# Gated causal cross-attention and feed-forward layer with scaled weights

A Trainium2 kernel in raw Bass, and a series of changes to it. Each change is traced through the code, then its result is given.

The kernel handles two batch rows per block, and in body n the attention of block n overlaps the feed-forward of block n − 1. The tensor engine does the matmuls and transposes into eight PSUM banks: two `work` banks, `pT_bank`, two `pv` banks and three `ffn` banks used in rotation. The scalar engine does Exp, Tanh, Gelu and copies, the vector engine does masking, normalisation and residuals, `gpsimd` builds the block-diagonal keys and the first feed-forward layer's low parts, and `sync` loads and stores. Block 0 also transposes the feed-forward weights through the `ffn` banks into `W` and tests whether any has low bits set, which chooses between an F32R and an F32 feed-forward path. Ordering between engines comes from hand-counted semaphores, and in the loops the awaited values are functions of the block number.

## The inputs

The reference program's inputs, by name, type and shape:

~~~text
x: float32 [64, 128, 256]
ctx_1024: float32 [64, 128, 256]
g_xattn: float32 [1]
g_ffn: float32 [1]
L0_xattn_Wq: float32 [16, 256, 16]
L0_xattn_Wk: float32 [16, 256, 16]
L0_xattn_Wv: float32 [16, 256, 16]
L0_xattn_Wo: float32 [256, 256]
L0_xattn_bo: float32 [256]
L0_ffn_w1_w: float32 [1024, 256]
L0_ffn_w1_s: float32 [1024]
L0_ffn_w2_w: float32 [1024, 256]
L0_ffn_w2_s: float32 [1024]
L0_ffn_h1_w: float32 [1024, 1024]
L0_ffn_h1_s: float32 [1024]
L0_ffn_h2_w: float32 [1024, 1024]
L0_ffn_h2_s: float32 [1024]
L0_ffn_w3_w: float32 [256, 1024]
L0_ffn_w3_s: float32 [256]
~~~

## The kernel

This version passes the check below.

~~~python
from contextlib import ExitStack
import concourse.bass as bass
from concourse import mybir
ALU = mybir.AluOpType
ACT = mybir.ActivationFunctionType
F32 = mybir.dt.float32
F32R = mybir.dt.float32r
I32 = mybir.dt.int32
AX_X = mybir.AxisListType.X
P = 128
ROWS = 2
TOK = ROWS * P
BANK = 512
LOW_BITS = 0xFFF
MASKED = -1e9
EPS = 1e-5
G_ORDER = [("To", 0), ("L2", 0), ("To", 1), ("O", 0), ("L2", 1), ("O", 1), ("N2", 0), ("L2", 2), ("X2", 0),
           ("N2", 1), ("L2", 3), ("X2", 1), ("x", 0), ("L3", 0), ("c", 0), ("L3", 1), ("Q", 0), ("L3", 2),
           ("K", 0), ("L3", 3), ("V", 0), ("V", 1), ("L4", 0), ("L4", 1)]
FFN_KINDS = ("L2", "L3", "L4")
HEAD_KINDS = ("x", "c", "Q", "K", "V")
WORK_STEPS = [s for s in G_ORDER if s[0] not in FFN_KINDS and s[0] != "N2"]
HEAD_STEPS = [s for s in WORK_STEPS if s[0] in HEAD_KINDS]
WORK_TAIL = len(WORK_STEPS) - len(HEAD_STEPS)
def program(nc, x, ctx_in, g_xattn, g_ffn, Wq, Wk, Wv, Wo, bo, w1, s1, w2, s2, h1, h1s, h2, h2s, w3, w3s, out):
    B, S, E = x.shape
    H, _, D = Wq.shape
    F = w1.shape[0]
    BLOCKS = B // ROWS
    KE = E // P
    KF = F // P
    NQ = ROWS * H // 4
    QROW = H // 4
    HPT = P // D
    SCALE = 1.0 / float(D) ** 0.5
    PAIRS = KF // 2
    assert S == P and H * D == E and KE == 2 and KF == NQ == 8 and QROW == 2 * KE
    W1_AT, W2_AT, H1_AT = 0, KE * F, 2 * KE * F
    H2_AT, W3_AT = H1_AT + KF * F, H1_AT + 2 * KF * F
    W_COLS = W3_AT + KF * E
    CHUNK = 4 * BANK
    chunks = []
    for w, at in ((w1, W1_AT), (w2, W2_AT)):
        chunks.append((w.rearrange("(o p) e -> p o e", p=P),
                       [([(4 * q + r, kt * P) for r in range(4)], at + kt * F + 4 * q * P)
                        for q in range(2) for kt in range(KE)]))
    for w, at in ((h1, H1_AT), (h2, H2_AT)):
        for q in range(2):
            for c in range(2):
                src = w[q * BANK:(q + 1) * BANK, c * BANK:(c + 1) * BANK].rearrange("(o p) e -> p o e", p=P)
                chunks.append((src, [([(r, k * P) for r in range(4)], at + (4 * c + k) * F + 4 * q * P)
                                     for k in range(4)]))
    chunks.append((w3.rearrange("(o p) e -> p o e", p=P),
                   [([(0, kt * P), (1, kt * P), (0, (kt + 1) * P), (1, (kt + 1) * P)], W3_AT + kt * E)
                    for kt in range(0, KF, 2)]))
    CHUNKS = len(chunks)
    groups = [(c, tiles, at) for c, (_, gs) in enumerate(chunks) for tiles, at in gs]
    GROUPS = len(groups)
    SLOTS = NQ + 3
    assert CHUNKS == SLOTS
    with ExitStack() as ctx:
        def sb(name, shape, dt=F32):
            return ctx.enter_context(nc.sbuf_tensor(name, shape, dt))
        def bank(name):
            return ctx.enter_context(nc.psum_tensor(name, [P, BANK], F32))
        def sem(name):
            return ctx.enter_context(nc.semaphore(name))
        W = sb("W", [P, W_COLS], F32R)
        wq = sb("wq", [P, KE, E])
        wk = sb("wk", [P, KE, E])
        wv = sb("wv", [P, KE, E])
        wo_nat = sb("wo_nat", [P, KE, E])
        woT = sb("woT", [P, KE, E])
        ident = sb("ident", [P, P])
        causal = sb("causal", [P, 4, P])
        headmask = sb("headmask", [P, HPT])
        bo_tg = sb("bo_tg", [P, E])
        s3_tg = sb("s3_tg", [P, E])
        gates_in = sb("gates_in", [P, 2])
        gates = sb("gates", [P, 2])
        s1_col = sb("s1_col", [P, KF])
        s2_col = sb("s2_col", [P, KF])
        half_s1 = sb("half_s1", [P, KF])
        half_s12 = sb("half_s12", [P, KF])
        h1s_col = sb("h1s_col", [P, KF])
        h2s_col = sb("h2s_col", [P, KF])
        minus_half = sb("minus_half", [P, ROWS])
        ones = sb("ones", [P, 1])
        low_max = sb("low_max", [P, CHUNKS], I32)
        low_all = sb("low_all", [P, 1], I32)
        inexact = sb("inexact", [P, 1])
        flag = sb("flag", [1, 1], I32)
        x_in = sb("x_in", [P, ROWS, E])
        c_in = sb("c_in", [P, ROWS, E])
        stats = sb("stats", [P, ROWS, 6])
        moments = sb("moments", [P, ROWS, 2])
        var_eps = sb("var_eps", [P, ROWS])
        rstd = sb("rstd", [P, ROWS])
        xn = sb("xn", [P, ROWS, E])
        xres = sb("xres", [P, ROWS, E])
        xT = sb("xT", [P, KE, TOK])
        cT = sb("cT", [P, KE, TOK])
        qT = sb("qT", [P, KE, TOK])
        kT = sb("kT", [P, KE, TOK])
        KSLOTS = 2
        kbd = sb("kbd", [P, KSLOTS, HPT, P])
        v1 = sb("v1", [P, ROWS, H, D + 1])
        PSLOTS = 4
        probs = sb("probs", [P, PSLOTS, 4, P])
        negmax = sb("negmax", [P, PSLOTS, 4])
        pT = sb("pT", [P, 2, 4, P])
        rden = sb("rden", [P, ROWS, H])
        heads = sb("heads", [P, ROWS, E])
        oT = sb("oT", [P, KE, TOK])
        x1 = sb("x1", [P, ROWS, E])
        x1_prev = sb("x1_prev", [P, ROWS, E])
        stats2 = sb("stats2", [P, ROWS, 6])
        moments2 = sb("moments2", [P, ROWS, 2])
        var_eps2 = sb("var_eps2", [P, ROWS])
        rstd2 = sb("rstd2", [P, ROWS])
        x2n = sb("x2n", [P, ROWS, E])
        wait_holder = sb("wait_holder", [P, 1])
        x2T_hi = sb("x2T_hi", [P, KE, TOK], F32R)
        x2T_lo = sb("x2T_lo", [P, KE, TOK], F32R)
        full = sb("full", [P, 4, TOK])
        y = sb("y", [P, ROWS, E])
        with nc.sbuf_tensor("wnat", [P, 2, CHUNK], F32) as wnat, \
                nc.sbuf_tensor("wstage", [P, 4, BANK], F32) as wstage, \
                nc.sbuf_tensor("wlow", [P, CHUNK], I32) as wlow:
            pass
        ha_hi = sb("ha_hi", [P, KF, TOK], F32R)
        ha_lo = sb("ha_lo", [P, KF, TOK], F32R)
        hb_hi = sb("hb_hi", [P, KF, TOK], F32R)
        hb_lo = sb("hb_lo", [P, KF, TOK], F32R)
        work = [bank("work0"), bank("work1")]
        pT_bank = bank("pT_bank")
        pv = [bank("pv0"), bank("pv1")]
        ffn = [bank("ffn0"), bank("ffn1"), bank("ffn2")]
        attn_w_in = sem("attn_w_in")
        wo_in = sem("wo_in")
        scales_in = sem("scales_in")
        gates_loaded = sem("gates_loaded")
        pool_const = sem("pool_const")
        gates_ready = sem("gates_ready")
        dve_const = sem("dve_const")
        chunk_in = [sem("chunk_in0"), sem("chunk_in1")]
        chunk_tested = sem("chunk_tested")
        low_ready = sem("low_ready")
        flag_steps = sem("flag_steps")
        wT_ready = sem("wT_ready")
        wT_copied = sem("wT_copied")
        stage_saved = [sem(f"stage_saved{i}") for i in range(4)]
        flag_sum = sem("flag_sum")
        flag_ready = sem("flag_ready")
        x_loaded = sem("x_loaded")
        c_loaded = sem("c_loaded")
        stats_ready = sem("stats_ready")
        moments_ready = sem("moments_ready")
        var_ready = sem("var_ready")
        rstd_ready = sem("rstd_ready")
        xn_ready = sem("xn_ready")
        xres_ready = sem("xres_ready")
        xT_ready, xT_copied = sem("xT_ready"), sem("xT_copied")
        cT_ready, cT_copied = sem("cT_ready"), sem("cT_copied")
        q_ready, q_copied = sem("q_ready"), sem("q_copied")
        k_ready, k_copied = sem("k_ready"), sem("k_copied")
        v_ready, v_copied = sem("v_ready"), sem("v_copied")
        kbd_ready = sem("kbd_ready")
        scores_ready = sem("scores_ready")
        masked_ready = sem("masked_ready")
        max_ready = sem("max_ready")
        probs_ready = sem("probs_ready")
        pT_ready, pT_copied = sem("pT_ready"), sem("pT_copied")
        pv_ready = sem("pv_ready")
        rden_ready = sem("rden_ready")
        heads_ready = sem("heads_ready")
        oT_ready, oT_copied = sem("oT_ready"), sem("oT_copied")
        o_ready = sem("o_ready")
        x1_ready = sem("x1_ready")
        stats2_ready = sem("stats2_ready")
        moments2_ready = sem("moments2_ready")
        var2_ready = sem("var2_ready")
        rstd2_ready = sem("rstd2_ready")
        x2n_ready = sem("x2n_ready")
        x2T_ready, x2hi_ready, x2lo_ready = sem("x2T_ready"), sem("x2hi_ready"), sem("x2lo_ready")
        x1_moved = sem("x1_moved")
        l1_ready, tanh_ready = sem("l1_ready"), sem("tanh_ready")
        silu_ready = sem("silu_ready")
        l1_full, l1_hi, l1_lo = sem("l1_full"), sem("l1_hi"), sem("l1_lo")
        l2_ready, l2_hi, l2_lo = sem("l2_ready"), sem("l2_hi"), sem("l2_lo")
        l3_ready, l3_hi, l3_lo = sem("l3_ready"), sem("l3_hi"), sem("l3_lo")
        l4_ready = sem("l4_ready")
        y_scaled, y_ready = sem("y_scaled"), sem("y_ready")
        y_stored = sem("y_stored")
        block = ctx.enter_context(nc.Block())
        def wait(eng, s, value):
            if not isinstance(value, int) or value > 0:
                eng.wait_ge(s, value)
        def quad_bank(t):
            return t % 2
        def step_bank(step):
            return WORK_STEPS.index(step) % 2
        def step_read_out(eng, n, step):
            kind, k = step
            s, per, more = {"To": (oT_copied, ROWS, k + 1), "O": (x1_ready, ROWS, k + 1),
                            "X2": (x2lo_ready, ROWS, k + 1), "x": (xT_copied, 1, 2), "c": (cT_copied, 1, 2),
                            "Q": (q_copied, 1, 2), "K": (k_copied, 1, 2), "V": (v_copied, ROWS, ROWS + k + 1)}[kind]
            wait(eng, s, per * n + more)
        def before_quad(eng, n, t):
            if t >= 2:
                wait(eng, masked_ready, NQ * n + (t - 1))
            else:
                step_read_out(eng, n - 1, WORK_STEPS[t - 2])
        def before_step(eng, n, step):
            i = WORK_STEPS.index(step)
            if isinstance(n, int) and n < 0 and i < WORK_TAIL + 2:
                return
            if i >= 2:
                step_read_out(eng, n, WORK_STEPS[i - 2])
            else:
                wait(eng, masked_ready, NQ * n + (NQ - 1 + i))
        FFN_USES = KF + 2 * PAIRS + ROWS
        assert FFN_USES % 3 == 0 and (GROUPS + 1) % 3 == 0
        L2_USE, L3_USE, L4_USE = KF, KF + PAIRS, KF + 2 * PAIRS
        def ffn_bank(u):
            return u % 3
        def before_ffn(eng, j, u):
            u -= 3
            if u < 0:
                j, u = j - 1, u + FFN_USES
            if u < L2_USE:
                wait(eng, l1_full, KF * j + (u + 1))
            elif u < L3_USE:
                wait(eng, l2_hi, 4 * PAIRS * j + 4 * (u - L2_USE + 1))
            elif u < L4_USE:
                wait(eng, l3_hi, 4 * PAIRS * j + 4 * (u - L3_USE + 1))
            else:
                wait(eng, y_scaled, ROWS * j + ROWS)
        @block.sync
        def _(sp):
            def load(n):
                wait(sp, xn_ready, ROWS * n)
                wait(sp, xres_ready, n)
                sp.dma_start(x_in[:], x[bass.ds(n * ROWS, ROWS)].rearrange("b p e -> p b e")).then_inc(x_loaded, 16)
                wait(sp, cT_ready, n)
                sp.dma_start(c_in[:], ctx_in[bass.ds(n * ROWS, ROWS)].rearrange("b p e -> p b e"))\
                    .then_inc(c_loaded, 16)
            def store(j):
                wait(sp, y_ready, ROWS * j + ROWS)
                sp.dma_start(out[bass.ds(j * ROWS, ROWS)].rearrange("b p e -> p b e"), y[:]).then_inc(y_stored, 16)
            load(0)
            for w, t in ((Wq, wq), (Wk, wk), (Wv, wv)):
                for kt in range(KE):
                    sp.dma_start(t[:, kt, :].rearrange("p (h d) -> p h d", h=H),
                                 w[:, kt * P:(kt + 1) * P, :].rearrange("h e d -> e h d")).then_inc(attn_w_in, 16)
            for c, (src, _) in enumerate(chunks):
                if c >= 2:
                    wait(sp, wT_ready, 4 * (c - 1) + 1)
                    wait(sp, chunk_tested, c - 1)
                sp.dma_start(wnat[:, c % 2, :].rearrange("p (o e) -> p o e", o=src.shape[1]), src)\
                    .then_inc(chunk_in[c % 2], 16)
            load(1)
            with sp.Fori(1, BLOCKS - 1) as n:
                load(n + 1)
                store(n - 1)
            store(BLOCKS - 2)
            store(BLOCKS - 1)
            sp.wait_ge(y_stored, 16 * BLOCKS)
        @block.gpsimd
        def _(pool):
            pool.memset(ident[:], 0.0).then_inc(pool_const, 1)
            pool.memset(causal[:], 0.0).then_inc(pool_const, 1)
            pool.memset(headmask[:], 1.0).then_inc(pool_const, 1)
            pool.memset(minus_half[:], -0.5).then_inc(pool_const, 1)
            pool.memset(ones[:], 1.0).then_inc(pool_const, 1)
            pool.memset(v1[:], 1.0).then_inc(pool_const, 1)
            pool.wait_ge(pool_const, 6)
            pool.affine_select(out=ident[:], in_=ident[:], compare_op=ALU.not_equal, fill=1.0, base=0,
                               pattern=[[-1, P]], channel_multiplier=1).then_inc(pool_const, 1)
            pool.affine_select(out=causal[:], in_=causal[:], compare_op=ALU.is_ge, fill=MASKED, base=0,
                               pattern=[[0, 4], [-1, P]], channel_multiplier=1).then_inc(pool_const, 1)
            pool.affine_select(out=headmask[:], in_=headmask[:], compare_op=ALU.is_ge, fill=0.0, base=0,
                               pattern=[[-D, HPT]], channel_multiplier=1).then_inc(pool_const, 1)
            pool.wait_ge(pool_const, 9)
            pool.affine_select(out=headmask[:], in_=headmask[:], compare_op=ALU.is_ge, fill=0.0, base=D - 1,
                               pattern=[[D, HPT]], channel_multiplier=-1).then_inc(pool_const, 1)
            pool.wait_ge(pool_const, 10)
            pool.wait_ge(dve_const, 4)
            def make_kbd(n, i):
                if i == 0:
                    wait(pool, k_copied, n + 1)
                wait(pool, scores_ready, n * NQ + 2 * (i - KSLOTS) + 2)
                row, kt = i // KE, i % KE
                pool.tensor_tensor(kbd[:, i % KSLOTS],
                                   kT[:, kt, row * P:(row + 1) * P].unsqueeze(1).broadcast_to([P, HPT, P]),
                                   headmask[:].unsqueeze(2).broadcast_to([P, HPT, P]), ALU.mult)\
                    .then_inc(kbd_ready, 1)
            def head(n):
                wait(pool, x_loaded, 16 * n + 16)
                wait(pool, x1_ready, ROWS * n)
                pool.tensor_tensor(xres[:], x_in[:], bo_tg[:].unsqueeze(1).broadcast_to([P, ROWS, E]), ALU.add)\
                    .then_inc(xres_ready, 1)
            def head_rstd(n):
                wait(pool, var_ready, n + 1)
                pool.tensor_tensor(rstd[:], var_eps[:], minus_half[:], ALU.pow).then_inc(rstd_ready, 1)
            def body(n, ffn_on=True, attn=True, next_head=True):
                j = n - 1
                for t in range(SLOTS):
                    if attn and t in (2, 4):
                        make_kbd(n, t // 2 + 1)
                    if ffn_on and 1 <= t <= NQ:
                        m = t - 1
                        wait(pool, l1_hi, j * KF + m + 1)
                        pool.tensor_tensor(ha_lo[:, m], full[:, m % 4], ha_hi[:, m], ALU.subtract)\
                            .then_inc(l1_lo, 1)
                for kind, k in G_ORDER:
                    if kind == "N2" and attn:
                        wait(pool, var2_ready, n * ROWS + k + 1)
                        pool.tensor_tensor(rstd2[:, k:k + 1], var_eps2[:, k:k + 1], minus_half[:, 0:1], ALU.pow)\
                            .then_inc(rstd2_ready, 1)
                    if kind == "N2" and k == 0 and next_head:
                        head_rstd(n + 1)
                        head(n + 1)
                    if kind == "K" and next_head:
                        make_kbd(n + 1, 0)
                        make_kbd(n + 1, 1)
            head_rstd(0)
            head(0)
            make_kbd(0, 0)
            make_kbd(0, 1)
            body(0, ffn_on=False)
            with pool.Fori(1, BLOCKS - 1) as n:
                body(n)
            body(BLOCKS - 1, next_head=False)
            body(BLOCKS, attn=False, next_head=False)
        @block.vector
        def _(dve):
            dve.wait_ge(scales_in, 6 * 16)
            dve.tensor_scalar(half_s1[:], s1_col[:], 0.5, None, ALU.mult).then_inc(dve_const, 1)
            dve.wait_ge(dve_const, 1)
            dve.tensor_tensor(half_s12[:], half_s1[:], s2_col[:], ALU.mult).then_inc(dve_const, 1)
            dve.wait_ge(gates_ready, 1)
            dve.tensor_scalar(bo_tg[:], bo_tg[:], gates[:, 0:1], None, ALU.mult).then_inc(dve_const, 1)
            dve.tensor_scalar(s3_tg[:], s3_tg[:], gates[:, 1:2], None, ALU.mult).then_inc(dve_const, 1)
            dve.wait_ge(pool_const, 10)
            def hold_wait():
                dve.memset(wait_holder[:], 0.0)
            def head_stats(n):
                wait(dve, x_loaded, 16 * n + 16)
                for b in range(ROWS):
                    dve.bn_stats(stats[:, b], x_in[:, b]).then_inc(stats_ready, 1)
                wait(dve, stats_ready, ROWS * n + ROWS)
                hold_wait()
                for b in range(ROWS):
                    dve.bn_aggr(moments[:, b], stats[:, b]).then_inc(moments_ready, 1)
                wait(dve, moments_ready, ROWS * n + ROWS)
                dve.tensor_scalar(var_eps[:], moments[:, :, 1], EPS, None, ALU.add).then_inc(var_ready, 1)
            def head_norm(n):
                wait(dve, rstd_ready, n + 1)
                wait(dve, xT_ready, n)
                for b in range(ROWS):
                    dve.tensor_scalar(xn[:, b], x_in[:, b], moments[:, b, 0:1], rstd[:, b:b + 1],
                                      ALU.subtract, ALU.mult).then_inc(xn_ready, 1)
            def keys(n):
                use = step_bank(("K", 0))
                wait(dve, k_ready, n + 1)
                wait(dve, kbd_ready, 2 * ROWS * n)
                dve.tensor_copy(kT[:], work[use][:].rearrange("p (m t) -> p m t", m=KE))\
                    .then_inc(k_copied, 1)
            def values(n, b):
                use = step_bank(("V", b))
                wait(dve, v_ready, ROWS * n + b + 1)
                wait(dve, pv_ready, NQ * n)
                dve.tensor_copy(v1[:, b, :, 0:D], work[use][:, 0:E].rearrange("p (h d) -> p h d", h=H))\
                    .then_inc(v_copied, 1)
            def mask_and_max(n, t):
                use = quad_bank(t)
                slot = t % PSLOTS
                wait(dve, scores_ready, n * NQ + t + 1)
                wait(dve, pT_ready, n * NQ + (t - PSLOTS + 1))
                dve.scalar_tensor_tensor(probs[:, slot], work[use][:].rearrange("p (h t) -> p h t", h=4), SCALE,
                                         causal[:], ALU.mult, ALU.add)\
                    .then_inc(masked_ready, 1)
                wait(dve, masked_ready, n * NQ + t + 1)
                dve.tensor_reduce(negmax[:, slot], probs[:, slot], AX_X, ALU.max, negate=True).then_inc(max_ready, 1)
            def normalise(n, b):
                o = pv[b][:, 0:H * (D + 1)].rearrange("p (h d) -> p h d", h=H)
                wait(dve, pv_ready, n * NQ + (b + 1) * QROW)
                dve.reciprocal(rden[:, b], o[:, :, D]).then_inc(rden_ready, 1)
                wait(dve, rden_ready, n * ROWS + b + 1)
                wait(dve, oT_ready, (n - 1) * ROWS + b + 1)
                dve.tensor_tensor(heads[:, b].rearrange("p (h d) -> p h d", h=H), o[:, :, 0:D],
                                  rden[:, b].unsqueeze(2).broadcast_to([P, H, D]), ALU.mult)\
                    .then_inc(heads_ready, 1)
            def l1_gate(j, m):
                use = ffn_bank(m)
                u, v = ffn[use][:, 0:TOK], ffn[use][:, TOK:2 * TOK]
                f = full[:, m % 4]
                wait(dve, tanh_ready, j * KF + m + 1)
                dve.scalar_tensor_tensor(f, f, 1.0, u, ALU.add, ALU.mult).then_inc(silu_ready, 1)
                wait(dve, silu_ready, j * KF + m + 1)
                dve.scalar_tensor_tensor(f, v, half_s12[:, m:m + 1], f, ALU.mult, ALU.mult)\
                    .then_inc(l1_full, 1)
                wait(dve, l1_full, j * KF + m + 1)
                wait(dve, l4_ready, ROWS * j)
                dve.tensor_copy(ha_hi[:, m], f).then_inc(l1_hi, 1)
            def lows(j, p, hi_sem, hi, lo, lo_sem):
                wait(dve, hi_sem, (j * PAIRS + p + 1) * 4)
                f = full[:, 2 * (p % 2):2 * (p % 2) + 2]
                dve.tensor_tensor(lo[:, 2 * p:2 * p + 2], f, hi[:, 2 * p:2 * p + 2], ALU.subtract)\
                    .then_inc(lo_sem, 1)
            def body(n, ffn_on=True, attn=True, next_head=True, weights=False):
                j = n - 1
                for t in range(SLOTS):
                    if attn and t < NQ:
                        mask_and_max(n, t)
                    if ffn_on and 1 <= t <= NQ:
                        l1_gate(j, t - 1)
                    if attn and t == QROW + 3:
                        normalise(n, 0)
                    if ffn_on and t == NQ + 1:
                        wait(dve, y_ready, ROWS * j)
                        wait(dve, x2n_ready, ROWS * j + ROWS)
                        dve.tensor_copy(x1_prev[:], x1[:]).then_inc(x1_moved, 1)
                    if weights:
                        dve.wait_ge(chunk_in[t % 2], 16 * (t // 2 + 1))
                        wait(dve, chunk_tested, t)
                        dve.tensor_scalar(wlow[:], wnat[:, t % 2].bitcast(I32), LOW_BITS, None, ALU.bitwise_and)\
                            .then_inc(low_ready, 1)
                        dve.wait_ge(low_ready, t + 1)
                        dve.tensor_reduce(low_max[:, t:t + 1], wlow[:], AX_X, ALU.max).then_inc(chunk_tested, 1)
                if attn:
                    normalise(n, 1)
                if weights:
                    dve.wait_ge(chunk_tested, CHUNKS)
                    dve.tensor_reduce(low_all[:], low_max[:], AX_X, ALU.max).then_inc(flag_steps, 1)
                    dve.wait_ge(flag_steps, 1)
                    dve.tensor_scalar(inexact[:], low_all[:], 1.0, None, ALU.min).then_inc(flag_steps, 1)
                if next_head:
                    head_stats(n + 1)
                for kind, k in G_ORDER:
                    if kind == "L2" and ffn_on:
                        lows(j, k, l2_hi, hb_hi, hb_lo, l2_lo)
                    if kind == "L3" and ffn_on:
                        lows(j, k, l3_hi, ha_hi, ha_lo, l3_lo)
                    if kind == "L4" and ffn_on:
                        use = ffn_bank(L4_USE + k)
                        wait(dve, l4_ready, ROWS * j + k + 1)
                        wait(dve, y_stored, 16 * j)
                        dve.tensor_tensor(y[:, k], ffn[use][:, 0:E], s3_tg[:], ALU.mult)\
                            .then_inc(y_scaled, 1)
                        wait(dve, y_scaled, ROWS * j + k + 1)
                        dve.tensor_tensor(y[:, k], y[:, k], x1_prev[:, k], ALU.add).then_inc(y_ready, 1)
                    if kind == "O" and attn:
                        use = step_bank((kind, k))
                        wait(dve, o_ready, n * ROWS + k + 1)
                        wait(dve, xres_ready, n + 1)
                        wait(dve, x1_moved, n)
                        dve.scalar_tensor_tensor(x1[:, k], work[use][:, 0:E], gates[:, 0:1], xres[:, k],
                                                 ALU.mult, ALU.add).then_inc(x1_ready, 1)
                        wait(dve, x1_ready, n * ROWS + k + 1)
                        dve.bn_stats(stats2[:, k], x1[:, k]).then_inc(stats2_ready, 1)
                        wait(dve, stats2_ready, n * ROWS + k + 1)
                        hold_wait()
                        dve.bn_aggr(moments2[:, k], stats2[:, k]).then_inc(moments2_ready, 1)
                        wait(dve, moments2_ready, n * ROWS + k + 1)
                        dve.tensor_scalar(var_eps2[:, k:k + 1], moments2[:, k, 1:2], EPS, None, ALU.add)\
                            .then_inc(var2_ready, 1)
                    if kind == "N2" and attn:
                        wait(dve, rstd2_ready, n * ROWS + k + 1)
                        wait(dve, x2T_ready, (n - 1) * ROWS + k + 1)
                        dve.tensor_scalar(x2n[:, k], x1[:, k], moments2[:, k, 0:1], rstd2[:, k:k + 1],
                                          ALU.subtract, ALU.mult).then_inc(x2n_ready, 1)
                        if k == 1 and next_head:
                            head_norm(n + 1)
                    if kind == "X2" and attn:
                        use = step_bank((kind, k))
                        wait(dve, x2hi_ready, n * ROWS + k + 1)
                        dve.tensor_tensor(x2T_lo[:, :, k * P:(k + 1) * P],
                                          work[use][:, 0:E].rearrange("p (m t) -> p m t", m=KE),
                                          x2T_hi[:, :, k * P:(k + 1) * P], ALU.subtract)\
                            .then_inc(x2lo_ready, 1)
                    if kind == "K" and next_head:
                        keys(n + 1)
                    if kind == "V" and next_head:
                        values(n + 1, k)
            head_stats(0)
            head_norm(0)
            keys(0)
            for b in range(ROWS):
                values(0, b)
            body(0, ffn_on=False, weights=True)
            dve.wait_ge(flag_sum, 1)
            dve.tensor_copy(flag[:], pT_bank[0:1, 0:1]).then_inc(flag_ready, 1)
            with dve.Fori(1, BLOCKS - 1) as n:
                body(n)
            body(BLOCKS - 1, next_head=False)
            body(BLOCKS, attn=False, next_head=False)
        @block.scalar
        def _(act):
            act.dma_start(gates_in[:, 0:1], g_xattn.rearrange("(a n) -> a n", a=1).partition_broadcast(P))\
                .then_inc(gates_loaded, 16)
            act.dma_start(gates_in[:, 1:2], g_ffn.rearrange("(a n) -> a n", a=1).partition_broadcast(P))\
                .then_inc(gates_loaded, 16)
            act.dma_start(bo_tg[:], bo.rearrange("(a n) -> a n", a=1).partition_broadcast(P))\
                .then_inc(scales_in, 16)
            act.dma_start(s3_tg[:], w3s.rearrange("(a n) -> a n", a=1).partition_broadcast(P))\
                .then_inc(scales_in, 16)
            for s, t in ((s1, s1_col), (s2, s2_col), (h1s, h1s_col), (h2s, h2s_col)):
                act.dma_start(t[:], s.rearrange("(m p) -> p m", p=P), allow_slow_non_contiguous=True).then_inc(scales_in, 16)
            act.dma_start(wo_nat[:], Wo.rearrange("(o p) e -> p o e", p=P)).then_inc(wo_in, 16)
            act.wait_ge(gates_loaded, 32)
            act.activation(gates[:], gates_in[:], ACT.Tanh).then_inc(gates_ready, 1)
            act.wait_ge(scales_in, 6 * 16)
            def copy_wT(g):
                act.wait_ge(wT_ready, g + 1)
                if g == 0:
                    dst = woT[:].rearrange("p k e -> p (k e)")
                else:
                    s = (g - 1) % 4
                    if g > 4:
                        act.wait_ge(stage_saved[s], 16 * ((g - 1) // 4))
                    dst = wstage[:, s]
                act.activation(dst, ffn[g % 3][:], ACT.Copy).then_inc(wT_copied, 1)
            def save_wT(g):
                _, _, at = groups[g - 1]
                act.wait_ge(wT_copied, g + 1)
                act.dma_start(W[:, at:at + BANK].bitcast(F32), wstage[:, (g - 1) % 4])\
                    .then_inc(stage_saved[(g - 1) % 4], 16)
            def head_step(n, kind):
                use = step_bank((kind, 0))
                src = work[use][:].rearrange("p (m t) -> p m t", m=KE)
                if kind == "x":
                    wait(act, xT_ready, n + 1)
                    wait(act, q_ready, n)
                    act.activation(xT[:], src, ACT.Copy).then_inc(xT_copied, 1)
                if kind == "c":
                    wait(act, cT_ready, n + 1)
                    wait(act, v_ready, ROWS * n)
                    act.activation(cT[:], src, ACT.Copy).then_inc(cT_copied, 1)
                if kind == "Q":
                    wait(act, q_ready, n + 1)
                    wait(act, scores_ready, NQ * n)
                    act.activation(qT[:], src, ACT.Copy).then_inc(q_copied, 1)
            def exps(n, t):
                slot = t % PSLOTS
                wait(act, max_ready, n * NQ + t + 1)
                for h in range(4):
                    last = act.activation(probs[:, slot, h], probs[:, slot, h], ACT.Exp,
                                          bias=negmax[:, slot, h:h + 1])
                last.then_inc(probs_ready, 1)
            def copy_pT(n, t):
                wait(act, pT_ready, n * NQ + t + 1)
                wait(act, pv_ready, n * NQ + (t - 1))
                act.activation(pT[:, t % 2], pT_bank[:].rearrange("p (h t) -> p h t", h=4), ACT.Copy)\
                    .then_inc(pT_copied, 1)
            def gelus(j, p, first_use, ready, scales, hi, hi_sem):
                use = ffn_bank(first_use + p)
                wait(act, ready, j * PAIRS + p + 1)
                for r in range(2):
                    m = 2 * p + r
                    src = ffn[use][:, r * TOK:(r + 1) * TOK]
                    act.activation(full[:, 2 * (p % 2) + r], src, ACT.Gelu, scale=scales[:, m:m + 1])\
                        .then_inc(hi_sem, 1)
                    act.activation(hi[:, m], src, ACT.Gelu, scale=scales[:, m:m + 1]).then_inc(hi_sem, 1)
            def body(n, ffn_on=True, attn=True, next_head=True, weights=False):
                j = n - 1
                for t in range(SLOTS):
                    if attn and 1 <= t <= NQ:
                        exps(n, t - 1)
                    if ffn_on and t < NQ:
                        use = ffn_bank(t)
                        wait(act, l1_ready, j * KF + t + 1)
                        wait(act, l3_lo, PAIRS * j)
                        if t >= 4:
                            wait(act, l1_lo, j * KF + (t - 3))
                        act.activation(full[:, t % 4], ffn[use][:, 0:TOK], ACT.Tanh, scale=half_s1[:, t:t + 1])\
                            .then_inc(tanh_ready, 1)
                    if attn and 2 <= t <= NQ + 1:
                        copy_pT(n, t - 2)
                    if weights:
                        for g in range(4 * t + 1, 4 * t + 5):
                            copy_wT(g)
                            if g > 1:
                                save_wT(g - 1)
                if weights:
                    save_wT(GROUPS)
                for kind, k in G_ORDER:
                    if kind == "L2" and ffn_on:
                        if k < 2:
                            wait(act, l1_lo, j * KF + KF)
                        else:
                            wait(act, l2_lo, j * PAIRS + (k - 1))
                        wait(act, l3_ready, j * PAIRS)
                        gelus(j, k, L2_USE, l2_ready, h1s_col, hb_hi, l2_hi)
                    if kind == "L3" and ffn_on:
                        if k < 2:
                            wait(act, l2_lo, j * PAIRS + (PAIRS - 1 + k))
                        else:
                            wait(act, l3_lo, j * PAIRS + (k - 1))
                        wait(act, l2_ready, j * PAIRS + PAIRS)
                        gelus(j, k, L3_USE, l3_ready, h2s_col, ha_hi, l3_hi)
                    if kind == "To" and attn:
                        use = step_bank((kind, k))
                        wait(act, oT_ready, n * ROWS + k + 1)
                        wait(act, o_ready, (n - 1) * ROWS + k + 1)
                        act.activation(oT[:, :, k * P:(k + 1) * P],
                                       work[use][:, 0:E].rearrange("p (m t) -> p m t", m=KE), ACT.Copy)\
                            .then_inc(oT_copied, 1)
                    if kind == "X2" and attn:
                        use = step_bank((kind, k))
                        wait(act, x2T_ready, n * ROWS + k + 1)
                        wait(act, l1_ready, KF * n)
                        act.activation(x2T_hi[:, :, k * P:(k + 1) * P],
                                       work[use][:, 0:E].rearrange("p (m t) -> p m t", m=KE), ACT.Copy)\
                            .then_inc(x2hi_ready, 1)
                    if kind in ("x", "c", "Q") and next_head:
                        head_step(n + 1, kind)
            copy_wT(0)
            for kind in ("x", "c", "Q"):
                head_step(0, kind)
            body(0, ffn_on=False, weights=True)
            with act.Fori(1, BLOCKS - 1) as n:
                body(n)
            body(BLOCKS - 1, next_head=False)
            body(BLOCKS, attn=False, next_head=False)
        @block.tensor
        def _(pe):
            def transpose_w(g):
                wait(pe, wT_copied, g - 2)
                if g == 0:
                    pe.wait_ge(wo_in, 16)
                    tiles = [wo_nat[:, o, kt * P:(kt + 1) * P] for kt in range(KE) for o in range(KE)]
                else:
                    c, where, _ = groups[g - 1]
                    pe.wait_ge(chunk_in[c % 2], 16 * (c // 2 + 1))
                    width = chunks[c][0].shape[2]
                    nat = wnat[:, c % 2, :].rearrange("p (o e) -> p o e", e=width)
                    tiles = [nat[:, o, e:e + P] for o, e in where]
                for i, tile in enumerate(tiles):
                    last = pe.transpose(ffn[g % 3][:, i * P:(i + 1) * P], tile, ident[:])
                last.then_inc(wT_ready, 1)
            def project(dst, lhsT, rhs):
                for kt in range(KE):
                    last = pe.matmul(dst, lhsT(kt), rhs(kt), start=kt == 0, stop=kt == KE - 1)
                return last
            def head_step(n, step):
                kind, k = step
                bank_ = work[step_bank(step)]
                before_step(pe, n - 1, step)
                if kind == "x":
                    wait(pe, xn_ready, ROWS * n + ROWS)
                    for kt in range(KE):
                        for b in range(ROWS):
                            last = pe.transpose(bank_[:, (kt * ROWS + b) * P:(kt * ROWS + b + 1) * P],
                                                xn[:, b, kt * P:(kt + 1) * P], ident[:])
                    last.then_inc(xT_ready, 1)
                if kind == "c":
                    wait(pe, c_loaded, 16 * n + 16)
                    for kt in range(KE):
                        for b in range(ROWS):
                            last = pe.transpose(bank_[:, (kt * ROWS + b) * P:(kt * ROWS + b + 1) * P],
                                                c_in[:, b, kt * P:(kt + 1) * P], ident[:])
                    last.then_inc(cT_ready, 1)
                if kind in ("Q", "K"):
                    w, src = (wq, xT) if kind == "Q" else (wk, cT)
                    wait(pe, xT_copied if kind == "Q" else cT_copied, n + 1)
                    for m in range(KE):
                        last = project(bank_[:, m * TOK:(m + 1) * TOK], lambda kt: w[:, kt, m * P:(m + 1) * P],
                                       lambda kt: src[:, kt])
                    last.then_inc(q_ready if kind == "Q" else k_ready, 1)
                if kind == "V":
                    project(bank_[:, 0:E], lambda kt: cT[:, kt, k * P:(k + 1) * P], lambda kt: wv[:, kt])\
                        .then_inc(v_ready, 1)
            def scores(n, t):
                use = quad_bank(t)
                row, q = t // QROW, t % QROW
                before_quad(pe, n, t)
                if t == 0:
                    wait(pe, q_copied, n + 1)
                wait(pe, kbd_ready, n * 2 * ROWS + (t // 2 + 1))
                pe.matmul(work[use][:], qT[:, q // 2, row * P:(row + 1) * P],
                          kbd[:, (t // 2) % KSLOTS, 4 * (q % 2):4 * (q % 2) + 4], start=True, stop=True)\
                    .then_inc(scores_ready, 1)
            def transpose_probs(n, t):
                wait(pe, probs_ready, n * NQ + t + 1)
                wait(pe, pT_copied, n * NQ + t)
                for h in range(4):
                    last = pe.transpose(pT_bank[:, h * P:(h + 1) * P], probs[:, t % PSLOTS, h], ident[:])
                last.then_inc(pT_ready, 1)
            def probs_values(n, t):
                row, q = t // QROW, t % QROW
                wait(pe, pT_copied, n * NQ + t + 1)
                if q == 0:
                    wait(pe, v_copied, n * ROWS + row + 1)
                    wait(pe, heads_ready, (n - 1) * ROWS + row + 1)
                for i in range(4):
                    h = 4 * q + i
                    last = pe.matmul(pv[row][:, h * (D + 1):(h + 1) * (D + 1)], pT[:, t % 2, i], v1[:, row, h],
                                     start=True, stop=True)
                last.then_inc(pv_ready, 1)
            def run(general, first, last_body, loop):
                def mm(dst, w, h, **flags):
                    if general:
                        w, h = w.bitcast(F32), h.bitcast(F32)
                    return pe.matmul(dst, w, h, **flags)
                def hidden(dst, weight_at, tiles, m, his, los, out_width):
                    n_mm = 2 * tiles
                    i = 0
                    for kt in range(tiles):
                        for part in (his, los):
                            at = weight_at + kt * out_width + m * P
                            last = mm(dst, W[:, at:at + P], part[:, kt], start=i == 0, stop=i == n_mm - 1)
                            i += 1
                    return last
                def body(n, ffn_on=True, attn=True, next_head=True, weights=False):
                    j = n - 1
                    for t in range(SLOTS):
                        if ffn_on and t < NQ:
                            use = ffn_bank(t)
                            before_ffn(pe, j, t)
                            if t == 0:
                                wait(pe, x2lo_ready, ROWS * j + ROWS)
                            hidden(ffn[use][:, 0:TOK], W1_AT, KE, t, x2T_hi, x2T_lo, F)
                            hidden(ffn[use][:, TOK:2 * TOK], W2_AT, KE, t, x2T_hi, x2T_lo, F).then_inc(l1_ready, 1)
                        if attn and t < NQ:
                            scores(n, t)
                        if attn and 2 <= t <= NQ + 1:
                            transpose_probs(n, t - 2)
                        if attn and t >= 3:
                            probs_values(n, t - 3)
                        if weights:
                            for g in range(4 * t + 1, 4 * t + 5):
                                transpose_w(g)
                    if weights:
                        pe.wait_ge(flag_steps, 2)
                        pe.wait_ge(pT_copied, NQ)
                        pe.matmul(pT_bank[0:1, 0:1], inexact[:], ones[:], start=True, stop=True).then_inc(flag_sum, 1)
                    for step in G_ORDER:
                        kind, k = step
                        if kind == "L2" and ffn_on:
                            use = ffn_bank(L2_USE + k)
                            before_ffn(pe, j, L2_USE + k)
                            if k == 0:
                                wait(pe, l1_hi, KF * j + KF)
                                wait(pe, l1_lo, KF * j + KF)
                            for r in range(2):
                                last = hidden(ffn[use][:, r * TOK:(r + 1) * TOK], H1_AT, KF, 2 * k + r,
                                              ha_hi, ha_lo, F)
                            last.then_inc(l2_ready, 1)
                        if kind == "L3" and ffn_on:
                            use = ffn_bank(L3_USE + k)
                            before_ffn(pe, j, L3_USE + k)
                            if k == 0:
                                wait(pe, l2_lo, PAIRS * j + PAIRS)
                            for r in range(2):
                                last = hidden(ffn[use][:, r * TOK:(r + 1) * TOK], H2_AT, KF, 2 * k + r,
                                              hb_hi, hb_lo, F)
                            last.then_inc(l3_ready, 1)
                        if kind == "L4" and ffn_on:
                            use = ffn_bank(L4_USE + k)
                            before_ffn(pe, j, L4_USE + k)
                            if k == 0:
                                wait(pe, l3_lo, PAIRS * j + PAIRS)
                            for kt in range(KF):
                                for i, part in enumerate((ha_hi, ha_lo)):
                                    last = mm(ffn[use][:, 0:E], part[:, kt, k * P:(k + 1) * P],
                                              W[:, W3_AT + kt * E:W3_AT + (kt + 1) * E],
                                              start=kt == 0 and i == 0, stop=kt == KF - 1 and i == 1)
                            last.then_inc(l4_ready, 1)
                        if kind in ("To", "O", "X2") and attn:
                            use = step_bank(step)
                            before_step(pe, n, step)
                            if kind == "O":
                                wait(pe, oT_copied, n * ROWS + k + 1)
                                project(work[use][:, 0:E], lambda kt: oT[:, kt, k * P:(k + 1) * P],
                                        lambda kt: woT[:, kt]).then_inc(o_ready, 1)
                            else:
                                src, ready, done = (heads, heads_ready, oT_ready) if kind == "To" else \
                                    (x2n, x2n_ready, x2T_ready)
                                wait(pe, ready, n * ROWS + k + 1)
                                for kt in range(KE):
                                    last = pe.transpose(work[use][:, kt * P:(kt + 1) * P],
                                                        src[:, k, kt * P:(kt + 1) * P], ident[:])
                                last.then_inc(done, 1)
                        if kind in HEAD_KINDS and next_head:
                            head_step(n + 1, step)
                if first == 0:
                    body(0, ffn_on=False, weights=True)
                    return
                with pe.Fori(1, BLOCKS - 1) as n:
                    body(n)
                body(BLOCKS - 1, next_head=False)
                body(BLOCKS, attn=False, next_head=False)
            pe.wait_ge(pool_const, 10)
            transpose_w(0)
            for step in HEAD_STEPS:
                if step[0] == "Q":
                    pe.wait_ge(attn_w_in, 3 * KE * 16)
                head_step(0, step)
            run(False, 0, None, None)
            pe.wait_ge(flag_ready, 1)
            for s in stage_saved:
                pe.wait_ge(s, 16 * (GROUPS // 4))
            any_inexact = pe.value_load(flag[0:1, 0:1])
            with pe.If(any_inexact > 0):
                run(True, 1, None, None)
            with pe.Else():
                run(False, 1, None, None)
_INS = ["x", "ctx_1024", "g_xattn", "g_ffn", "L0_xattn_Wq", "L0_xattn_Wk", "L0_xattn_Wv", "L0_xattn_Wo",
        "L0_xattn_bo", "L0_ffn_w1_w", "L0_ffn_w1_s", "L0_ffn_w2_w", "L0_ffn_w2_s", "L0_ffn_h1_w", "L0_ffn_h1_s",
        "L0_ffn_h2_w", "L0_ffn_h2_s", "L0_ffn_w3_w", "L0_ffn_w3_s"]
def kernel(**inputs):
    import numpy as np
    import concourse.bacc as bacc
    from concourse.bass_utils import run_bass_kernel_spmd
    nc = bacc.Bacc("TRN2", target_bir_lowering=False, num_devices=1)
    arrays, args = {}, []
    for name in _INS:
        a = np.ascontiguousarray(inputs[name])
        arrays[f"in_{name}"] = a
        args.append(nc.dram_tensor(f"in_{name}", a.shape, mybir.dt.from_np(a.dtype), kind="ExternalInput").ap())
    shape = arrays["in_x"].shape
    args.append(nc.dram_tensor("out", shape, F32, kind="ExternalOutput").ap())
    program(nc, *args)
    result = run_bass_kernel_spmd(nc, [arrays], core_ids=[0])
    return result.results[0]["out"]
~~~

## The check

Each version is built for the chip and then run in the instruction-level simulator with its race detector on. The run must end, and the outputs must be finite and agree with the reference within bounds. A version can fail by a data race (a PSUM bank conflict among them), a semaphore race, a deadlock, NaN or inf, wrong values, a read of memory that it has not written, or a refusal by the build. The simulator fills memory that was never written with NaN and refuses most reads of bytes that still belong to an earlier tile.

## Change 1, to the kernel above

~~~diff
--- before.py
+++ after.py
@@ -461,7 +461,7 @@
                         wait(dve, x1_ready, n * ROWS + k + 1)
                         dve.bn_stats(stats2[:, k], x1[:, k]).then_inc(stats2_ready, 1)
                         wait(dve, stats2_ready, n * ROWS + k + 1)
-                        hold_wait()
+                        dve.wait_ge(pool_const, 10)
                         dve.bn_aggr(moments2[:, k], stats2[:, k]).then_inc(moments2_ready, 1)
                         wait(dve, moments2_ready, n * ROWS + k + 1)
                         dve.tensor_scalar(var_eps2[:, k:k + 1], moments2[:, k, 1:2], EPS, None, ALU.add)\
@@ -507,7 +507,7 @@
             act.dma_start(s3_tg[:], w3s.rearrange("(a n) -> a n", a=1).partition_broadcast(P))\
                 .then_inc(scales_in, 16)
             for s, t in ((s1, s1_col), (s2, s2_col), (h1s, h1s_col), (h2s, h2s_col)):
-                act.dma_start(t[:], s.rearrange("(m p) -> p m", p=P), allow_slow_non_contiguous=True).then_inc(scales_in, 16)
+                act.dma_start(t[:], s.rearrange("(m p) -> p m", p=P)).then_inc(scales_in, 16)
             act.dma_start(wo_nat[:], Wo.rearrange("(o p) e -> p o e", p=P)).then_inc(wo_in, 16)
             act.wait_ge(gates_loaded, 32)
             act.activation(gates[:], gates_in[:], ACT.Tanh).then_inc(gates_ready, 1)
~~~

The change replaces the `hold_wait()` before the `stats2` `bn_aggr` with `dve.wait_ge(pool_const, 10)`, and drops `allow_slow_non_contiguous=True` from the loads of the four scale columns. Two things are to be checked: whether `bn_aggr` into `moments2` reads `stats2` only after `bn_stats` has written it, and whether the build accepts the rearranged loads into `s1_col`, `s2_col`, `h1s_col` and `h2s_col` as written.

`dve.bn_stats(stats2[:, k], x1[:, k])` adds 1 to `stats2_ready`, and `wait(dve, stats2_ready, n * ROWS + k + 1)` still stands ahead of `bn_aggr`. Each block adds 2, so that count names the write of row k in block n. `pool_const` receives six memset and four `affine_select` increments, ten in all, and the vector engine has already waited for 10 in its prologue. The new wait passes at once, and the read of `stats2` still follows its write.

Each scale vector holds 8 × 128 = 1024 values. `s.rearrange("(m p) -> p m", p=P)` gives a source of 128 rows with step 1 and a last dimension of 8 elements with step 128. No two elements of a row are neighbours in DRAM. The Trainium skill's page "DMA: Bandwidth & Descriptors" says that a strided last dimension lowers to one descriptor per element.

`allow_slow_non_contiguous=True` was this call's permission for that pattern. The first pass, `s1` into `s1_col`, now asks for it without permission, and the build refuses the call.

Verdict: the build refuses it.

Result: the version was refused by the build.

~~~text
ValueError: Your last dimension for in_L0_ffn_w1_s ap.ap=[[1, 128], [128, 8]] isn't contiguous! This results in O(n) DMAs for 1 element each. Fix or silence with `dma_start(..., allow_slow_non_contiguous=True)` or `with nc.allow_non_contiguous_dma(reason=...)`, which add [1, 1] padding
  line 825, in kernel: program(nc, *args)
  line 499, in program: @block.scalar
  line 510, in _: act.dma_start(t[:], s.rearrange("(m p) -> p m", p=P)).then_inc(scales_in, 16)
~~~

## Change 2, to the kernel above

~~~diff
--- before.py
+++ after.py
@@ -227,6 +227,9 @@
         def before_ffn(eng, j, u):
             u -= 3
             if u < 0:
+                if isinstance(j, int) and j == 0:
+                    wait(eng, wT_copied, GROUPS + 1)
+                    return
                 j, u = j - 1, u + FFN_USES
             if u < L2_USE:
                 wait(eng, l1_full, KF * j + (u + 1))
@@ -235,7 +238,7 @@
             elif u < L4_USE:
                 wait(eng, l3_hi, 4 * PAIRS * j + 4 * (u - L3_USE + 1))
             else:
-                wait(eng, y_scaled, ROWS * j + ROWS)
+                wait(eng, y_scaled, ROWS * j + (u - L4_USE + 1))
         @block.sync
         def _(sp):
             def load(n):
@@ -329,7 +332,8 @@
             make_kbd(0, 0)
             make_kbd(0, 1)
             body(0, ffn_on=False)
-            with pool.Fori(1, BLOCKS - 1) as n:
+            body(1)
+            with pool.Fori(2, BLOCKS - 1) as n:
                 body(n)
             body(BLOCKS - 1, next_head=False)
             body(BLOCKS, attn=False, next_head=False)
@@ -492,7 +496,8 @@
             body(0, ffn_on=False, weights=True)
             dve.wait_ge(flag_sum, 1)
             dve.tensor_copy(flag[:], pT_bank[0:1, 0:1]).then_inc(flag_ready, 1)
-            with dve.Fori(1, BLOCKS - 1) as n:
+            body(1)
+            with dve.Fori(2, BLOCKS - 1) as n:
                 body(n)
             body(BLOCKS - 1, next_head=False)
             body(BLOCKS, attn=False, next_head=False)
@@ -620,7 +625,8 @@
             for kind in ("x", "c", "Q"):
                 head_step(0, kind)
             body(0, ffn_on=False, weights=True)
-            with act.Fori(1, BLOCKS - 1) as n:
+            body(1)
+            with act.Fori(2, BLOCKS - 1) as n:
                 body(n)
             body(BLOCKS - 1, next_head=False)
             body(BLOCKS, attn=False, next_head=False)
@@ -699,7 +705,7 @@
                     last = pe.matmul(pv[row][:, h * (D + 1):(h + 1) * (D + 1)], pT[:, t % 2, i], v1[:, row, h],
                                      start=True, stop=True)
                 last.then_inc(pv_ready, 1)
-            def run(general, first, last_body, loop):
+            def run(general, first):
                 def mm(dst, w, h, **flags):
                     if general:
                         w, h = w.bitcast(F32), h.bitcast(F32)
@@ -788,7 +794,8 @@
                 if first == 0:
                     body(0, ffn_on=False, weights=True)
                     return
-                with pe.Fori(1, BLOCKS - 1) as n:
+                body(1)
+                with pe.Fori(2, BLOCKS - 1) as n:
                     body(n)
                 body(BLOCKS - 1, next_head=False)
                 body(BLOCKS, attn=False, next_head=False)
@@ -798,15 +805,15 @@
                 if step[0] == "Q":
                     pe.wait_ge(attn_w_in, 3 * KE * 16)
                 head_step(0, step)
-            run(False, 0, None, None)
+            run(False, 0)
             pe.wait_ge(flag_ready, 1)
             for s in stage_saved:
                 pe.wait_ge(s, 16 * (GROUPS // 4))
             any_inexact = pe.value_load(flag[0:1, 0:1])
             with pe.If(any_inexact > 0):
-                run(True, 1, None, None)
+                run(True, 1)
             with pe.Else():
-                run(False, 1, None, None)
+                run(False, 1)
 _INS = ["x", "ctx_1024", "g_xattn", "g_ffn", "L0_xattn_Wq", "L0_xattn_Wk", "L0_xattn_Wv", "L0_xattn_Wo",
         "L0_xattn_bo", "L0_ffn_w1_w", "L0_ffn_w1_s", "L0_ffn_w2_w", "L0_ffn_w2_s", "L0_ffn_h1_w", "L0_ffn_h1_s",
         "L0_ffn_h2_w", "L0_ffn_h2_s", "L0_ffn_w3_w", "L0_ffn_w3_s"]
~~~

The change peels `body(1)` out of the loop on four engines, makes `before_ffn` wait on `wT_copied` for the first uses, waits on `y_scaled` per row, and trims `run`'s parameters. Two things are to be checked: whether the `y_scaled` count covers the last read of the `ffn` bank being reused, and whether every engine still runs each block once, in step with `load` and `store`.

`FFN_USES` is 8 + 8 + 2 = 18 and the bank is `u % 3`, so uses 1 and 2 of a block take over banks 1 and 2 from uses 16 and 17 of the block before. Those are the L4 rows, read by `dve.tensor_tensor(y[:, k], ffn[use][:, 0:E], s3_tg[:], ALU.mult)`, with one `y_scaled` increment per row. With j the earlier block, the new count is 2j + 1 for use 16 and 2j + 2 for use 17, each the increment of the read that frees that bank. In block 0, uses 0 to 2 wait for `wT_copied` at 45, which `copy_wT(0)` to `copy_wT(44)` supply before the scalar engine reaches `body(1)`.

Four engines run `body(0, ...)`, `body(1)`, 2 to BLOCKS − 2 in the loop, then BLOCKS − 1 and BLOCKS, each once for four or more blocks. `sync` loads 0, 1 and then 2 to BLOCKS − 1, and stores every block once. Apart from those three uses, every count is computed from n and the place in the body, so an integer 1 asks for what the loop asked for at n = 1. `run` reads neither dropped parameter.

Verdict: it passes the check.

Result: the version passed the check.

## Change 3, on top of change 2

~~~diff
--- before.py
+++ after.py
@@ -227,9 +227,6 @@
         def before_ffn(eng, j, u):
             u -= 3
             if u < 0:
-                if isinstance(j, int) and j == 0:
-                    wait(eng, wT_copied, GROUPS + 1)
-                    return
                 j, u = j - 1, u + FFN_USES
             if u < L2_USE:
                 wait(eng, l1_full, KF * j + (u + 1))
~~~

The change removes from `before_ffn` the branch that waits for `wT_copied` to reach `GROUPS + 1` when `j` is the integer 0. Two things are to be checked: whether every `copy_wT` read of an `ffn` bank is complete before `hidden` first writes that bank, and whether the counts that `before_ffn` now computes for block −1 are handled properly by `wait`.

The scalar engine runs `copy_wT(g)` for g from 0 to 44, with one `wT_copied` increment each. `save_wT(44)` waits for 45 before it starts the DMA from slot (44 − 1) % 4 = 3. The Trainium skill's page "PSUM — Partial Sum Buffer" states that an increment attached to an engine instruction fires on its completion, so 45 means that every read of an `ffn` bank has ended. Before `run(True, 1)` or `run(False, 1)` the tensor engine waits for `16 * (GROUPS // 4)` = 176 on each `stage_saved`. On slot 3 that includes `save_wT(44)`, the eleventh DMA. The first `hidden` therefore follows all 45 reads.

The peeled `body(1)` passes j as the integer 0, so uses 0, 1 and 2 become uses 15, 16 and 17 of block −1. The counts are −16 + 16 = 0 on `l3_hi`, then −2 + 1 = −1 and −2 + 2 = 0 on `y_scaled`. `wait` drops an integer that is not above 0, so none of the three is emitted. The loop starts at n = 2, where the counts are 16, 1 and 2, all supplied by feed-forward block 0.

Verdict: it passes the check.

Result: the version passed the check.

## Change 4, on top of change 2

~~~diff
--- before.py
+++ after.py
@@ -238,7 +238,7 @@
             elif u < L4_USE:
                 wait(eng, l3_hi, 4 * PAIRS * j + 4 * (u - L3_USE + 1))
             else:
-                wait(eng, y_scaled, ROWS * j + (u - L4_USE + 1))
+                wait(eng, y_scaled, ROWS * j + ROWS)
         @block.sync
         def _(sp):
             def load(n):
@@ -332,8 +332,7 @@
             make_kbd(0, 0)
             make_kbd(0, 1)
             body(0, ffn_on=False)
-            body(1)
-            with pool.Fori(2, BLOCKS - 1) as n:
+            with pool.Fori(1, BLOCKS - 1) as n:
                 body(n)
             body(BLOCKS - 1, next_head=False)
             body(BLOCKS, attn=False, next_head=False)
~~~

The change makes `before_ffn` wait for all `ROWS` increments of `y_scaled` in the earlier block, and returns the `gpsimd` loop to a start of 1 without a peeled `body(1)`. Two things are to be checked: whether the `y_scaled` count is reached without depending on the matmul that waits for it, and whether the `gpsimd` blocks and semaphore counts match those of the engines that peel `body(1)`.

Uses 1 and 2 of block j take over banks 1 and 2 from uses 16 and 17 of block j − 1, and both now wait for `y_scaled` at 2(j − 1) + 2 = 2j. Increment 2j comes from the vector engine's scaling of L4 row 1 of block j − 1, behind `wait(dve, l4_ready, ROWS * j + k + 1)`. The tensor engine's L4 steps stand at the end of `G_ORDER` in one body, and the waiting `hidden` calls stand at t = 1 and 2 of the next. The scaling's wait on `y_stored` names stores of older blocks. The count therefore comes wholly from work ahead of the waiting matmul, and it covers both banks' reads.

On `gpsimd`, block 0 is followed by 1 to BLOCKS − 2 in the loop, then BLOCKS − 1 and BLOCKS, the sequence of the engines that peel `body(1)`. A full body adds 4 to `kbd_ready`, 8 to `l1_lo`, 2 to `rstd2_ready` and 1 to `rstd_ready` and `xres_ready`. At n = 1 it awaits `scores_ready` 10, 12, 14 and 16, `var2_ready` 3 and 4, and `k_copied` 3, the values that an integer 1 gives.

Verdict: it passes the check.

Result: the version passed the check.
